# A change to a kernel

A Trainium2 kernel in raw Bass. Each change is traced through the code before it is run; then its result is given, and at the end why.

## The kernel

This version passes the check below. Parts that the changes do not touch are left out, as marked.

~~~python
from contextlib import ExitStack
import concourse.bass as bass
from concourse import mybir
ALU = mybir.AluOpType
ACT = mybir.ActivationFunctionType
AX = mybir.AxisListType
F32 = mybir.dt.float32
F32R = mybir.dt.float32r
BF16 = mybir.dt.bfloat16
I32 = mybir.dt.int32
P = 128
B, S, D = 8, 512, 128
TOK = B * S
TPC = S // P
TILES = TOK // P
H, HD = 16, 8
E = 8
# ... lines 18 to 29 left out
def macaron(nc, x, alpha, w_qkv0, bias_rows0, wo0, wo0_t, wfc0, router0, expert_bias, up0, down0,
            w_qkv1, wo1, router1, up1, down1, out, stop_after=99):
    ctx = ExitStack()
    with ctx:
        def sb(name, shape, dt=F32, stack=ctx):
            return stack.enter_context(nc.sbuf_tensor(name, shape, dt))
        def sem(name):
            return ctx.enter_context(nc.semaphore(name))
        ps = ctx.enter_context(nc.psum_tensor("ps", [P, 8, 512], F32))
        X = sb("X", [P, TILES, D])
        XT = sb("XT", [P, TOK])
# ... lines 41 to 43 left out
        before = sb("before", [P, P], BF16)
        ones_b = sb("ones_b", [P, P], BF16)
        ones_f = sb("ones_f", [P, P])
        half_neg = sb("half_neg", [P, TPC])
        rw = [sb("rw0", [P, E]), sb("rw1", [P, E])]
        ebias = sb("ebias", [P, 2, E])
        logits = sb("logits", [P, TILES, E])
        cw = sb("cw", [P, B, E, TPC])
        gated = sb("gated", [P, 1])
        rows = nc.dram_tensor("weight_rows", (2 * B, E // 2 * S), F32).ap()
# ... lines 54 to 58 left out
        xn = sb("xn", [P, TPC, D])
        xT_c = sb("xT_c", [P, S])
        alpha_s = sb("alpha_s", [P, 1])
        col = sb("col", [P, 24])
# ... lines 63 to 68 stand in the diff
        bar = sem("phase_barrier")
        stored = sem("stored")
        step = sem("route_step")
        names = ["P", "F0a", "A0", "F0b", "F1a", "A1", "F1b"]
        sems = {}
        for n in names:
            kinds = ["tr_done", "xt_copied", "lg_done", "lg_copied", "var_ready", "rstd_ready", "xn_ready"]
# ... lines 76 to 79 left out
            if n == "P":
                kinds.append("split_done")
            if n[0] == "F":
                kinds += ["split_done", "up_done", "pre_done", "hi_done", "lo_done", "down_done", "y_copied", "y_back", "x_added"]
# ... lines 84 to 92 left out
            sems[n] = {k: sem(f"{n}_{k}") for k in kinds}
        ENGINES = 4
        LAG, RING, SLOTS = (4, 5), (5, 8), (4, 8)
# ... lines 96 to 103 left out
        def norm_stats_vector(eng, s, i, c):
# ... lines 105 to 111 left out
            eng.tensor_scalar(var_eps[:, :], mv[:, :, 1], EPS, None, ALU.add).then_inc(s["var_ready"], 1)
        def norm_apply_vector(eng, s, i, c):
            eng.wait_ge(s["rstd_ready"], i + 1)
            eng.wait_ge(s["tr_done"], i + 1)
            for t in range(TPC):
                last = eng.tensor_scalar(xn[:, t, :], X[:, bass.ds(TPC * c + t, 1), :].rearrange("p a d -> p (a d)"),
                                         mv[:, t, 0:1], rstd[:, t:t + 1], ALU.subtract, ALU.mult)
            last.then_inc(s["xn_ready"], 1)
        def norm_logits_vector(eng, s, i, c, lay, bank=7):
            eng.wait_ge(s["lg_done"], i + 1)
            lg = ps[:, bank, 0:TPC * E].rearrange("p (t e) -> p t e", e=E)
            dst = logits[:, bass.ds(TPC * c, TPC), :]
            eng.tensor_tensor(dst, lg, ebias[:, lay, :].unsqueeze(1).to_broadcast([P, TPC, E]),
                              ALU.add).then_inc(s["lg_copied"], 1)
        def norm_gpsimd(eng, s, i):
            eng.wait_ge(s["var_ready"], i + 1)
            eng.tensor_tensor(rstd[:, :], var_eps[:, :], half_neg[:, :], ALU.pow).then_inc(s["rstd_ready"], 1)
        def norm_turn_tensor(eng, s, i, bank=6):
            eng.wait_ge(s["xn_ready"], i + 1)
            eng.wait_ge(s["xt_copied"], 2 * i + 2)
            for t in range(TPC):
# ... lines 133 to 139 stand in the diff
                                  start=True, stop=True)
            last.then_inc(s["lg_done"], 1)
        def norm_scalar(eng, s, i, c, lay, bank=6):
            eng.wait_ge(s["tr_done"], i + 2)
            if lay is not None:
                eng.wait_ge(s["lg_copied"], i + 1)
            eng.activation(xT_c[:, :], ps[:, bank, :], ACT.Copy).then_inc(s["xt_copied"], 1)
            eng.activation(XT[:, bass.ds(c * S, S)], ps[:, bank, :], ACT.Copy).then_inc(s["xt_copied"], 1)
        def norm_credits_tensor(eng, s):
            eng.sem_inc(s["tr_done"], 1)
        def norm_credits_scalar(eng, s):
            eng.sem_inc(s["xt_copied"], 2)
# ... lines 152 to 178 left out
                chunk(2 * k + 1, 1, 2)
        def split_gpsimd(eng, s, XS, c, p):
            hi, lo = XS[:, p, 0, :], XS[:, p, 1, :]
            xt = XT[:, bass.ds(c * S, S)]
# ... lines 183 to 189 stand in the diff
                norm_credits_tensor(eng, s)
            eng.sem_inc(s["y_back"], 1)
            def up(c, p, done, j):
                e, hb = divmod(j, HB)
                n = c * N + j
                if j == 0:
                    eng.wait_ge(s["split_done"], c + 1)
                if done * N + j >= 4 // G:
                    eng.wait_ge(s["prod_done"] if lay == 0 else s["pre_done"], n + 1 - 4 // G)
                for g in range(G):
                    bank = (j * G + g) % 4
                    cols = slice((hb * G + g) * P, (hb * G + g + 1) * P)
                    eng.matmul(ps[:, bank, :], w_lo[:, e, cols], XS[:, p, 0, :], start=True, stop=False)
                    eng.matmul(ps[:, bank, :], w_hi[:, e, cols], XS[:, p, 1, :], start=False, stop=False)
                    last = eng.matmul(ps[:, bank, :], w_hi[:, e, cols], XS[:, p, 0, :], start=False, stop=True)
                last.then_inc(s["up_done"], 1)
            def down(c, p, done, j):
                e, hb = divmod(j, HB)
                n = c * N + j
                if lay == 0:
                    eng.wait_ge(s["lo_done"], n + 1)
                elif on_pool(j):
# ... lines 212 to 217 stand in the diff
                eng.matmul(y, dn_lo[:, e, hb, :], hi, start=(j == 0), stop=False)
                eng.matmul(y, dn_hi[:, e, hb, :], lo, start=False, stop=False)
                eng.matmul(y, dn_hi[:, e, hb, :], hi, start=False, stop=(j == N - 1)).then_inc(s["down_done"], 1)
            def turn_back(c, p):
                eng.wait_ge(s["y_copied"], c)
                for t in range(TPC):
                    last = eng.transpose(ps[:, 4 + p, t * P:(t + 1) * P], yT[:, t * P:(t + 1) * P], ident[:, :])
                last.then_inc(s["y_back"], 1)
            def chunk(c, p, done):
                for j in range(N):
# ... lines 228 to 232 left out
                    if done:
# ... lines 234 to 237 left out
                        if nxt in (0, 1) and j == at["score"]:
                            norm_logits_tensor(eng, s, c - 1, nxt)
# ... lines 240 to 245 left out
        def copy_y_scalar(eng, s, N, yT, c, p):
            eng.wait_ge(s["down_done"], c * N)
            eng.wait_ge(s["y_back"], c)
            eng.activation(yT[:, :], ps[:, 4 + p, :], ACT.Copy).then_inc(s["y_copied"], 1)
        def gated_scalar(eng, s, h, hl, yT, nxt):
            U, HB, G = ffn_shape(0)
# ... lines 252 to 258 stand in the diff
                    eng.wait_ge(s["prod_done"], n + 1)
                else:
                    eng.wait_ge(s["weighed"], c * (E * HB) + j - NSH * HB + 1)
                if done * N + j >= slots:
                    eng.wait_ge(s["down_done"], n - slots + 1)
                eng.activation(hl[:, 0, j % slots, :], h[:, j % ring, :], ACT.Copy).then_inc(s["hi_done"], 1)
            def chunk(c, p, done):
                for j in range(N):
                    n = c * N + j
                    eng.wait_ge(s["up_done"], n + 1)
                    if done * N + j >= ring:
                        eng.wait_ge(s["lo_done"], n - ring + 1)
                    eng.activation(h[:, j % ring, :], ps[:, (j * G) % 4, :], ACT.Silu).then_inc(s["pre_done"], 1)
# ... lines 272 to 286 left out
        def squared_scalar(eng, s, h, hl, yT, nxt):
            U, HB, G = ffn_shape(1)
# ... lines 289 to 291 left out
            def chunk(c, p, done):
                for j in range(N):
# ... lines 294 to 297 left out
                    if not on_pool(j):
# ... lines 299 to 301 left out
                        eng.activation(hl[:, 0, j % slots, :], z, ACT.Copy).then_inc(s["hi_done"], 1)
# ... lines 303 to 311 left out
        def add_y_vector(eng, s, c, p):
            eng.wait_ge(s["y_back"], c + 1)
            x_c = tiles_of(c - 1)
            eng.tensor_tensor(x_c, x_c, ps[:, 4 + p, :].rearrange("p (t d) -> p t d", d=D), ALU.add).then_inc(s["x_added"], 1)
# ... lines 316 to 324 left out
        def gated_vector(eng, s, h, hl, nxt):
            U, HB, G = ffn_shape(0)
# ... lines 327 to 329 left out
            def rest(c, j):
                eng.wait_ge(s["hi_done"], c * N + j + 1)
                eng.tensor_tensor(hl[:, 1, j % slots, :], h[:, j % ring, :], hl[:, 0, j % slots, :].bitcast(F32),
                                  ALU.subtract).then_inc(s["lo_done"], 1)
            def chunk(c, p, done):
                for j in range(N):
                    z = h[:, j % ring, :]
                    eng.wait_ge(s["pre_done"], c * N + j + 1)
                    eng.tensor_tensor(z, z, ps[:, (j * G + 1) % 4, :], ALU.mult).then_inc(s["prod_done"], 1)
# ... lines 339 to 350 left out
        def squared_vector(eng, s, h, hl, cwb, loads, nxt):
            U, HB, G = ffn_shape(1)
# ... lines 353 to 355 left out
            def rest(c, j):
                eng.wait_ge(s["hi_done"], c * own_part(N) + own_part(j + 1))
                eng.tensor_tensor(hl[:, 1, j % slots, :], h[:, j % ring, :], hl[:, 0, j % slots, :].bitcast(F32),
                                  ALU.subtract).then_inc(s["lo_done"], 1)
            def chunk(c, p, done):
                for j in range(N):
# ... lines 362 to 369 left out
                    eng.wait_ge(s["up_done"], n + 1)
                    eng.scalar_tensor_tensor(out=h[:, j % ring, :], in0=ps[:, j % 4, :], scalar=0.0,
                                             in1=cwb[:, j // HB, :], op0=ALU.max, op1=ALU.mult).then_inc(s["pre_done"], 1)
# ... lines 373 to 384 left out
            if nxt != "end":
                norm_vector(eng, s, B - 1, B - 1, nxt)
        def gated_gpsimd(eng, s, XS, h, cwb, loads, nxt):
# ... lines 388 to 395 stand in the diff
                    z = h[:, j % ring, :]
                    if r % (E * HB // 2) == 0:
                        eng.wait_ge(weights_in[2 * r // (E * HB)], 16 * (loads + c + 1))
                    eng.wait_ge(s["prod_done"], c * N + j + 1)
                    eng.tensor_tensor(z, z, cwb[:, r // HB, :], ALU.mult).then_inc(s["weighed"], 1)
# ... lines 401 to 403 left out
            if nxt != "end":
                norm_gpsimd(eng, s, B - 1)
        def squared_gpsimd(eng, s, XS, h, hl, nxt):
# ... lines 407 to 414 stand in the diff
                        continue
                    n = c * N + j
                    z, hi, lo = h[:, j % ring, :], hl[:, 0, j % slots, :], hl[:, 1, j % slots, :]
# ... lines 418 to 423 left out
                    eng.tensor_tensor(lo, z, hi.bitcast(F32), ALU.subtract).then_inc(s["lo_pool"], 1)
# ... lines 425 to 429 left out
        def gate_gpsimd(eng):
            eng.tensor_tensor(gated[:, :], half_neg[:, 0:1], half_neg[:, 0:1], ALU.mult)
            eng.drain()
        def weights_sync(eng, s, lay, cw_t, cwb, turned, n):
            used, each = (s["weighed"], E * HB0) if lay == 0 else (s["pre_done"], E * HB1)
            eng.wait_ge(step, turned)
            eng.dma_start(rows_view, cw_t[:, :, :]).then_inc(weights_out, 16)
            eng.wait_ge(weights_out, 16 * (n + 1))
            for c in range(B):
                for half in range(2):
                    if c > 0:
                        eng.wait_ge(used, (c - 1) * each + (half + 1) * each // 2)
# ... lines 442 to 455 stand in the diff
                eng.drain()
                eng.tensor_reduce(m[:, 2, :], work[:, 1], AX.X, ALU.max)
                eng.drain()
                eng.tensor_tensor(oh[:, k], work[:, 1], be(m[:, 2, :]), ALU.is_equal)
                eng.drain()
                if k == 0:
                    eng.scalar_tensor_tensor(out=work[:, 2].rearrange("p t e -> p (t e)"),
                                             in0=oh[:, 0].rearrange("p t e -> p (t e)"), scalar=NEG,
                                             in1=logits[:, :, :].rearrange("p t e -> p (t e)"),
# ... lines 465 to 481 stand in the diff
                t3 = ps[:, 1, :].rearrange("p (k e t) -> p k e t", k=2, e=E)
# ... lines 483 to 491 stand in the diff
                eng.drain()
                for k in range(2):
                    eng.tensor_tensor(rank[:, k], cum[:, :, k * TILES:(k + 1) * TILES].rearrange("p e t -> p t e"),
# ... lines 495 to 515 stand in the diff
            if lay == 1:
                eng.wait_ge(step, n + 3)
                rhs = oh_b[:, :, :, :].rearrange("p k e t -> p (k e t)")
                eng.matmul(ps[:, 0, :], before[:, :], rhs, start=True, stop=True)
                eng.matmul(ps[:, 1, :], ones_b[:, :], rhs, start=True, stop=True).then_inc(step, 1)
        def turn_weights_tensor(eng, m0):
            eng.wait_ge(step, m0 + 1)
            flat = cw[:, :, :, :].rearrange("p c e t -> p (c e t)")
            for k in range(2):
                last = eng.transpose(ps[:, 6, k * P:(k + 1) * P], flat[:, k * P:(k + 1) * P], ident[:, :])
            last.then_inc(step, 1)
        def keep_weights_scalar(eng, cw_t, m0, lay):
            eng.wait_ge(step, m0 + 2)
            eng.activation(cw_t[:, :, :], ps[:, 6, 0:2 * P].rearrange("p (k q) -> p k q", k=2),
                           ACT.Copy if lay == 0 else ACT.Sqrt).then_inc(step, 1)
        ROUTE_STEPS = [6, 7]
        def route_buffers(scratch, oh_b):
            taken = [0]
            def b(*shape):
                n = 1
                for k in shape:
                    n *= k
                flat = scratch[:, taken[0]:taken[0] + n]
                taken[0] += n
                if len(shape) == 2:
# ... lines 541 to 547 stand in the diff
        def run(name, body):
            with nc.Block() as block:
                body(block)
        OUT = 7
# ... lines 552 to 557 left out
        def tail_steps(s, lay, rows_of, on, oT, rden, bank=OUT):
            def turn_out_tensor(eng, n, t):
                eng.wait_ge(s["ot_copied"], TPC * n)
                eng.wait_ge(s["on_ready"], TPC * n + t)
                for g in range(4):
                    last = eng.transpose(ps[:, bank, g * P:(g + 1) * P], rows_of(t, g), ident[:, :])
                last.then_inc(s["on_tr"], 1)
            def divide_vector(eng, n, t):
# ... lines 566 to 569 left out
                eng.tensor_tensor(on[:, t, :].rearrange("p (h d) -> p h d", d=HD), v[:, :, 0:HD],
                                  rden.unsqueeze(2).to_broadcast([P, H, HD]), ALU.mult).then_inc(s["on_ready"], 1)
# ... lines 572 to 576 left out
            def copy_back_scalar(eng, n):
                eng.wait_ge(s["oT_tr"], n)
                eng.activation(oT[:, :], ps[:, bank, :], ACT.Copy).then_inc(s["oT_ready"], 1)
# ... lines 580 to 585 left out
            def residual_vector(eng, n, chunk):
                eng.wait_ge(s["o_done"], n)
                x_c = tiles_of(chunk)
                eng.tensor_tensor(x_c, x_c, ps[:, bank, :].rearrange("p (t d) -> p t d", d=D),
                                  ALU.add).then_inc(s["x_added"], 1)
# ... lines 591 to 599 left out
        with ExitStack() as st:
# ... lines 601 to 609 left out
            def body(block):
                s = sems["P"]
                @block.sync
                def _(eng):
# ... lines 614 to 617 left out
                    eng.dma_start(ebias[:, 0, :], expert_bias.to_broadcast([P, E])).then_inc(load["small"], 16)
# ... lines 619 to 652 left out
                def _(eng):
                    eng.wait_ge(consts_ready, 2)
                    for c in range(B + 1):
                        if c < B:
                            eng.wait_ge(s["xn_ready"], c + 1)
                            if c >= 6:
                                eng.wait_ge(s["xt_copied"], c - 5)
# ... lines 660 to 664 left out
                        if c > 0:
                            eng.wait_ge(s["xt_copied"], c)
# ... lines 667 to 670 left out
                    eng.matmul(ps[:, 6, 0:D], wo_t[:, :], wfc[:, :], start=True, stop=True).then_inc(step, 1)
                    barrier(eng, 0)
                @block.scalar
                def _(eng):
                    for c in range(B):
                        eng.wait_ge(s["tr_done"], c + 1)
                        eng.activation(XT[:, c * S:(c + 1) * S], ps[:, c % 6, :], ACT.Copy).then_inc(s["xt_copied"], 1)
                    eng.wait_ge(load["up0"], 16)
                    eng.activation(up0_hi[:, :, :].rearrange("p u n -> p (u n)"), stage[:, :],
                                   ACT.Copy).then_inc(s["split_done"], 1)
                    eng.wait_ge(step, 1)
# ... lines 682 to 684 left out
                def _(eng):
                    eng.wait_ge(load["x"], 16)
                    for c in range(B):
# ... lines 688 to 694 left out
                        eng.tensor_scalar(var_0[:, tiles[0]:tiles[0] + TPC], mv_0[:, tiles[0]:tiles[0] + TPC, 1], EPS,
                                          None, ALU.add).then_inc(s["var_ready"], 1)
# ... lines 697 to 707 left out
                    eng.wait_ge(s["split_done"], 1)
# ... lines 709 to 715 left out
        def ffn_phase(name, lay, nxt):
            s = sems[name]
            n0, b0 = state["step"], state["bar"]
            state["step"] += ROUTE_STEPS[lay]
            state["bar"] += 1
            U, HB, G = ffn_shape(lay)
            number = ["F0a", "F0b", "F1a", "F1b"].index(name)
            load_number = 2 if name == "F1b" else 1
            m0 = n0 + 3 + lay
            w_hi, w_lo = (up0_hi, up0_lo) if lay == 0 else (up1_hi, up1_lo)
            with ExitStack() as st:
                XS = sb(f"{name}_xs", [P, 2, 2, S], F32R, st)
                h = sb(f"{name}_h", [P, RING[lay], S], F32, st)
                hl = sb(f"{name}_hl", [P, 2, SLOTS[lay], S], F32R, st)
                yT = sb(f"{name}_yT", [P, S], F32, st)
                cw_t = sb(f"{name}_cw_t", [P, 2, P], F32, st)
                oh_b = sb(f"{name}_r_ohb", [P, 2, E, TILES], BF16, st)
                dn_hi = sb(f"{name}_dn_hi", [P, U, HB, D], F32R, st)
                dn_lo = sb(f"{name}_dn_lo", [P, U, HB, D], F32R, st)
                if lay == 0:
                    dn_raw = dn0
                    scratch = dn1[:, :, :, :].rearrange("p u b d -> p (u b d)")
                else:
                    dn_raw = dn1
                    scratch = sb(f"{name}_cwb", [P, E * S], F32, st)[:, :]
                cwb = scratch.rearrange("p (e q) -> p e q", e=E)
                buf = route_buffers(scratch, oh_b)
                def body(block):
                    w_raw = h[:, :, :].rearrange("p n q -> p (n q)")
                    w_top, w_rest = (a[:, :, :].rearrange("p u n -> p (u n)") for a in (w_hi, w_lo))
                    @block.sync
                    def _(eng):
                        if lay == 1:
                            eng.wait_ge(bar, ENGINES * b0)
                            eng.dma_start(w_raw, up1).then_inc(load["up1"], 16)
                            eng.dma_start(dn1[:, :, :, :], down1).then_inc(load["dn1"], 16)
                        weights_sync(eng, s, lay, cw_t, cwb, m0 + 3, number)
                    @block.tensor
                    def _(eng):
                        route_tensor(eng, buf, n0, lay)
# ... lines 756 to 772 stand in the diff
                        else:
                            squared_scalar(eng, s, h, hl, yT, nxt)
# ... lines 775 to 781 stand in the diff
                            squared_vector(eng, s, h, hl, cwb, B * number, nxt)
                        barrier(eng, b0)
# ... lines 784 to 795 stand in the diff
                            squared_gpsimd(eng, s, XS, h, hl, nxt)
                        barrier(eng, b0)
                run(name, body)
        def window(t):
            lo, hi = max(0, t * P - HALO), min(S, t * P - HALO + WIN)
            return lo, hi, lo - (t * P - HALO), hi - (t * P - HALO)
        def attn0():
# ... lines 803 to 805 left out
            TURNED = 3 * TPC
            BEHIND, LAST = 8, 10
            TURN, OUT0, SPARE = 3, 6, 7
            s = sems[name]
            b0, n0 = state["bar"], state["step"]
            state["bar"] += 1
            state["step"] += 5
            with ExitStack() as st:
# ... lines 814 to 836 left out
                pad_ready = sem("A0_pad_ready")
# ... lines 838 to 845 left out
                def body(block):
                    @block.gpsimd
                    def _(eng):
# ... lines 849 to 877 left out
                        def spread(number, g):
                            eng.wait_ge(s["taken"], number + 1)
# ... lines 880 to 884 left out
                        def values(c, done, m):
                            if done:
                                eng.wait_ge(s["pv_done"], UNITS * (c - 1) + 13 + m)
                            eng.tensor_tensor(VA[:, m, :, 0:HD], v_new[:, m, :].rearrange("p (h d) -> p h d", d=HD),
                                              bv[:, :].rearrange("p (h d) -> p h d", d=HD),
                                              ALU.add).then_inc(s["va_ready"], 1)
# ... lines 891 to 919 left out
                    def _(eng):
                        norm_credits_scalar(eng, s)
                        eng.preload_act_table(ACT.Exp)
                        eng.activation(col[:, 17:18], alpha_s[:, :], ACT.Exp, scale=-1.0).then_inc(step, 1)
                        eng.wait_ge(step, n0 + 3)
                        eng.activation(col[:, 22:23], ps[:, 0, 0:1], ACT.Exp, scale=-1.0).then_inc(step, 1)
                        def input_scalar(chunk):
                            eng.activation(xa[:, :], XT[:, bass.ds(chunk * S, S)], ACT.Copy).then_inc(s["xs_ready"], 1)
                        def take_v(k):
# ... lines 929 to 931 left out
                            eng.activation(v_new[:, :, :].rearrange("p t d -> p (t d)"), ps[:, SPARE, :],
                                           ACT.Copy).then_inc(s["v_taken"], 1)
                        def take_turned(number, dst):
                            eng.wait_ge(s["qk_tr"], number + 1)
                            eng.activation(dst, ps[:, TURN, :], ACT.Copy).then_inc(s["taken"], 1)
                        def take_shifted(number, dst):
                            eng.wait_ge(s["qk_tr"], number + 1)
# ... lines 939 to 942 left out
                        def weights(c, u):
                            m, n = u % 4, UNITS * c + u
                            _, _, w0, w1 = window(m)
                            for i in range(2):
# ... lines 947 to 949 left out
                                eng.activation(PT[:, m, i, :, w0:w1], two(4 + i, w0, w1),
                                               ACT.Exp).then_inc(s["exp_done"], 1)
                        def copy_out(c, g):
                            eng.wait_ge(s["pv_done"], UNITS * c + 4 * g + 4)
                            eng.wait_ge(s["on_tr"], TPC * (c + 1))
                            eng.activation(OT[:, g, :], ps[:, OUT0, :], ACT.Copy).then_inc(s["ot_copied"], 1)
# ... lines 956 to 958 left out
                        def chunk(c, p, done):
                            first = done == 0
                            for n in range(UNITS):
# ... lines 962 to 968 left out
                                number = 2 + TURNED * c + group_turn(n)
# ... lines 970 to 973 left out
                                if n % 4 == 2:
                                    if first and g == 0:
                                        eng.wait_ge(s["qk_tr"], number + 1)
# ... lines 977 to 1008 left out
                    def _(eng):
# ... lines 1010 to 1049 left out
                        eng.drain().then_inc(step, 1)
                        def take_q(k):
# ... lines 1052 to 1054 left out
                            eng.scalar_tensor_tensor(out=qs[:, 0],
# ... lines 1056 to 1058 left out
                                                     op0=ALU.mult, op1=ALU.add).then_inc(s["qs_ready"], 1)
                        def take_k(k):
# ... lines 1061 to 1063 left out
                            eng.tensor_tensor(qs[:, 1], ps[:, SPARE, :].rearrange("p (t d) -> p t d", d=D),
                                              bk[:, :].unsqueeze(1).to_broadcast([P, TPC, D]),
                                              ALU.add).then_inc(s["qs_ready"], 1)
# ... lines 1067 to 1112 left out
                    def _(eng):
                        norm_credits_tensor(eng, s)
                        eng.sem_inc(s["on_tr"], TPC)
                        eng.wait_ge(step, n0 + 2)
                        eng.matmul(ps[:, 0, 0:1], ones_f[:, :], col[:, 20:21], start=True, stop=True).then_inc(step, 1)
# ... lines 1118 to 1122 left out
                        def turn(number, src, g):
                            eng.wait_ge(s["taken"], number)
# ... lines 1125 to 1175 left out
                        eng.wait_ge(step, n0 + 5)
# ... lines 1177 to 1179 left out
                        def chunk(c, p, done):
                            first = done == 0
                            for n in range(UNITS):
# ... lines 1183 to 1195 left out
                                number = 2 + TURNED * c + group_turn(n)
# ... lines 1197 to 1202 left out
                                if n % 4 == 2:
                                    if g > 0:
                                        eng.wait_ge(s["m_ready"], c * HALVES + 8 * g)
                                        turn(number, QA[:, p], g - 1)
                                    elif not first:
                                        eng.wait_ge(s["m_ready"], c * HALVES)
                                        turn(number, QA[:, 1 - p], 3)
                                    else:
                                        eng.wait_ge(s["taken"], number)
# ... lines 1212 to 1219 left out
                                    if done == 2:
                                        eng.wait_ge(s["x_added"], c - 1)
                                    project(2)
                                if n == 3:
                                    eng.wait_ge(s["v_taken"], c + 1)
                                    norm_turn_tensor(eng, s, c, SPARE)
                                if n == 5:
                                    norm_logits_tensor(eng, s, c, nxt, SPARE)
                                if n == 6:
                                    eng.wait_ge(s["lg_copied"], c + 2)
                                    eng.wait_ge(s["xs_ready"], c + 2)
                                    project(0)
                                if n == 7:
                                    eng.wait_ge(s["qs_ready"], 2 * (c + 1) + 1)
                                    project(1)
# ... lines 1235 to 1244 left out
                        for n in range(LAST):
# ... lines 1246 to 1248 left out
                                turn(2 + TURNED * B, QA[:, 1], 3)
                            if n < BEHIND:
                                shifted(B - 1, n + UNITS - BEHIND, 2 + TURNED * B + 1 if n == 4 else None)
                            if n == 3:
                                eng.wait_ge(s["x_added"], B - 1)
                                norm_turn_tensor(eng, s, B, SPARE)
                            if n == 5:
                                norm_logits_tensor(eng, s, B, nxt, SPARE)
                        eng.wait_ge(s["lg_copied"], B + 2)
                        for t in range(TPC):
                            turn_out(eng, B, t)
                        turn_back(eng, B)
                        project_out(eng, B)
                        eng.wait_ge(s["x_added"], B)
                        norm_turn_tensor(eng, s, B + 1, SPARE)
                        norm_logits_tensor(eng, s, B + 1, nxt, SPARE)
                        barrier(eng, b0)
                run(name, body)
        def attn1():
            name, lay, nxt = "A1", 1, 1
            s = sems[name]
            b0 = state["bar"]
            state["bar"] += 1
# ... lines 1272 to 1280 left out
            with ExitStack() as st:
                def ab(n, shape, dt=F32):
                    return sb(f"{name}_{n}", shape, dt, st)
                oT = ab("oT", [P, S])
# ... lines 1285 to 1296 left out
                TURN = 3
# ... lines 1298 to 1313 left out
                pad_ready = sem("A1_pad_ready")
# ... lines 1315 to 1331 left out
                def load_rows_gpsimd(eng, c):
                    eng.wait_ge(s["k_done"], c + 1)
                    gate(eng)
                    eng.tensor_copy(xa[:, :], XT[:, bass.ds(((c + 1) % B) * S, S)]).then_inc(s["xa_ready"], 1)
                def load_values_gpsimd(eng, c, first):
# ... lines 1337 to 1339 left out
                    eng.tensor_copy(xT_c[:, :], XT[:, bass.ds(c * S, S)]).then_inc(s["xv_ready"], 1)
                def take_q_vector(eng, k, bank):
# ... lines 1342 to 1348 left out
                    eng.tensor_tensor(QA[:, :, 16:24], q3, QA[:, :, 0:8].bitcast(F32),
                                      ALU.subtract).then_inc(s["q_taken"], 1)
# ... lines 1351 to 1353 left out
                def take_k_vector(eng, k, bank):
# ... lines 1355 to 1361 left out
                    eng.scalar_tensor_tensor(out=KA[:, :, 8:16], in0=k3, scalar=-2.0, in1=KA[:, :, 0:8].bitcast(F32),
                                             op0=ALU.mult, op1=ALU.subtract).then_inc(s["k_taken"], 1)
# ... lines 1364 to 1366 left out
                def take_v_vector(eng, k, bank):
                    eng.wait_ge(s["v_done"], k + 1)
                    eng.wait_ge(s["pvh_done"], k * PAIRS + 1)
                    eng.tensor_copy(VA[:, 0:TPC * H * VC].rearrange("p (h r) -> p h r", r=VC)[:, :, 0:HD],
                                    rows_of_bank(bank)).then_inc(s["v_taken"], 1)
# ... lines 1372 to 1420 left out
                def turned_vector(eng, k, i, bank=ROWS):
                    eng.wait_ge(s["qk_tr"], k * TURNS + i + 1)
                    eng.tensor_copy((QT, KT)[i % 2][:, i // 2, :], ps[:, bank, :]).then_inc(s["turned"], 1)
# ... lines 1424 to 1436 left out
                def add_back_vector(eng, n, chunk):
                    eng.wait_ge(s["o_done"], n)
                    eng.tensor_tensor(xa[:, :].rearrange("p (t d) -> p t d", d=D), tiles_of(chunk),
                                      ps[:, ROWS, :].rearrange("p (t d) -> p t d", d=D), ALU.add).then_inc(s["x_added"], 1)
# ... lines 1441 to 1447 left out
                    eng.tensor_scalar(var_eps[:, :], mv[:, :, 1], EPS, None, ALU.add).then_inc(s["var_ready"], 1)
# ... lines 1449 to 1459 left out
                    eng.tensor_copy(xT_c[:, :], ps[:, ROWS, :]).then_inc(s["xt_copied"], 1)
# ... lines 1461 to 1473 left out
                def body(block):
                    @block.gpsimd
                    def _(eng):
# ... lines 1477 to 1486 left out
                        def add(c, m, h):
# ... lines 1488 to 1543 left out
                    def _(eng):
# ... lines 1545 to 1549 left out
                        def main(c, m, first):
# ... lines 1551 to 1564 left out
                            def burst(g, after):
                                n0 = 8 * g
# ... lines 1567 to 1630 left out
                    def _(eng):
# ... lines 1632 to 1651 left out
                        def main(c, m, first):
# ... lines 1653 to 1673 left out
                            def burst(g, after):
                                n0 = 8 * g
# ... lines 1676 to 1842 left out
~~~

## The check

Each version is built for the chip and then run in the instruction-level simulator with its race detector on. The run must end, and the outputs must be finite and agree with the reference within bounds. A version can fail by a data race, a semaphore race, a deadlock, NaN or inf, wrong values, a read of memory that it has not written, or a refusal by the build. The simulator fills memory that was never written with NaN and refuses most reads of bytes that still belong to an earlier tile.

## Change 1, to the kernel above

~~~diff
--- before.py
+++ after.py
@@ -63,6 +63,7 @@
         load = {k: sem(f"load_{k}") for k in ("x", "up0", "up1", "rest", "small", "dn1")}
         up1_top, up1_split = sem("up1_top"), sem("up1_split")
         dn_top, dn_split = sem("dn_top"), sem("dn_split")
+        xs_top, restart_ready = sem("xs_top"), sem("restart_ready")
         weights_out = sem("weights_out")
         weights_in = [sem("weights_in0"), sem("weights_in1")]
         consts_ready = sem("consts_ready")
@@ -132,8 +133,8 @@
             for t in range(TPC):
                 last = eng.transpose(ps[:, bank, t * P:(t + 1) * P], xn[:, t, :], ident[:, :])
             last.then_inc(s["tr_done"], 1)
-        def norm_logits_tensor(eng, s, i, lay, bank=7):
-            eng.wait_ge(s["xt_copied"], 2 * i + 4)
+        def norm_logits_tensor(eng, s, i, lay, bank=7, copies=1):
+            eng.wait_ge(s["xt_copied"], 2 * i + 2 + copies)
             eng.wait_ge(s["lg_copied"], i + 1)
             for t in range(TPC):
                 last = eng.matmul(ps[:, bank, t * E:(t + 1) * E], xT_c[:, t * P:(t + 1) * P], rw[lay][:, :],
@@ -183,7 +184,7 @@
             eng.tensor_copy(hi, xt)
             eng.drain()
             eng.tensor_tensor(lo, xt, hi.bitcast(F32), ALU.subtract).then_inc(s["split_done"], 1)
-        def ffn_tensor(eng, s, lay, XS, hl, yT, w_hi, w_lo, dn_hi, dn_lo, nxt):
+        def ffn_tensor(eng, s, lay, XS, hl, yT, w_hi, w_lo, dn_hi, dn_lo, nxt, number):
             U, HB, G = ffn_shape(lay)
             N, lag, slots, at = U * HB, LAG[lay], SLOTS[lay], AT[lay]
             if nxt != "end":
@@ -212,6 +213,8 @@
                     eng.wait_ge(s["lo_pool"], c * pool_part(N) + pool_part(j + 1))
                 else:
                     eng.wait_ge(s["lo_done"], c * own_part(N) + own_part(j + 1))
+                if j == 0 and done == 0:
+                    eng.wait_ge(dn_split, number + 1)
                 if j == 0 and done == 2:
                     eng.wait_ge(s["x_added"], c - 1)
                 y, hi, lo = ps[:, 4 + p, :], hl[:, 0, j % slots, :], hl[:, 1, j % slots, :]
@@ -252,7 +255,6 @@
             N, slots, ring, at = U * HB, SLOTS[0], RING[0], AT[0]
             if nxt != "end":
                 norm_credits_scalar(eng, s)
-            eng.preload_act_table(ACT.Silu)
             def top(c, done, j):
                 n = c * N + j
                 if j < NSH * HB:
@@ -388,8 +390,7 @@
             U, HB, G = ffn_shape(0)
             N, ring, at = U * HB, RING[0], AT[0]
             def chunk(c, p, done):
-                if done:
-                    eng.wait_ge(s["up_done"], c * N)
+                eng.wait_ge(s["up_done"], c * N if done else 1)
                 split_gpsimd(eng, s, XS, (c + 1) % B, 1 - p)
                 for j in range(NSH * HB, N):
                     r = j - NSH * HB
@@ -407,8 +408,7 @@
             U, HB, G = ffn_shape(1)
             N, slots, ring, at = U * HB, SLOTS[1], RING[1], AT[1]
             def chunk(c, p, done):
-                if done:
-                    eng.wait_ge(s["up_done"], c * N)
+                eng.wait_ge(s["up_done"], c * N if done else 1)
                 split_gpsimd(eng, s, XS, (c + 1) % B, 1 - p)
                 for j in range(N):
                     if not on_pool(j):
@@ -442,14 +442,16 @@
                     eng.dma_start(cwb[:, half * (E // 2):(half + 1) * (E // 2), :].rearrange("p e q -> p (e q)"),
                                   rows[2 * c + half:2 * c + half + 1, :].to_broadcast([P, E // 2 * S]))\
                         .then_inc(weights_in[half], 16)
-        def route_vector(eng, buf, n, lay, m0):
-            work, oh, oh_b, m, ex, pr, rank, tot, cum, incr = buf
+        def route_vector(eng, buf, n, lay, n_restart):
+            work, oh, oh_b, m, ex, pr, rank, tot, cum, restart = buf
             def be(a):
                 return a.unsqueeze(2).to_broadcast([P, TILES, E])
             src = logits
             for k in range(2):
                 eng.tensor_reduce(m[:, k, :], src[:, :, :], AX.X, ALU.max)
                 eng.drain()
+                if k == 1:
+                    eng.tensor_tensor(ex[:, 0, :], m[:, 1, :], m[:, 0, :], ALU.subtract).then_inc(step, 1)
                 eng.tensor_tensor(work[:, 0], src[:, :, :], be(m[:, k, :]), ALU.is_equal)
                 eng.drain()
                 eng.tensor_tensor(work[:, 1], work[:, 0], incr[:, :].unsqueeze(1).to_broadcast([P, TILES, E]), ALU.mult)
@@ -465,17 +467,19 @@
                                              op0=ALU.mult, op1=ALU.add)
                     eng.drain()
                     src = work[:, 2]
-            eng.tensor_tensor(ex[:, 0, :], m[:, 1, :], m[:, 0, :], ALU.subtract).then_inc(step, 1)
-            for k in range(2):
-                eng.tensor_copy(oh_b[:, k].rearrange("p e t -> p t e"), oh[:, k])
+            if lay == 1:
+                for k in range(2):
+                    eng.tensor_copy(oh_b[:, k].rearrange("p e t -> p t e"), oh[:, k])
             eng.drain().then_inc(step, 1)
             eng.wait_ge(step, n + 3)
-            eng.tensor_scalar(ex[:, 2, :], ex[:, 1, :], 1.0, None, ALU.add)
+            eng.tensor_scalar(ex[:, 2, :], ex[:, 1, :], 1.0, 2.0, ALU.add, ALU.mult)
             eng.drain()
             eng.reciprocal(pr[:, 0, :], ex[:, 2, :])
             eng.drain()
             eng.tensor_tensor(pr[:, 1, :], ex[:, 1, :], pr[:, 0, :], ALU.mult)
             eng.drain()
+            for k in range(2):
+                eng.tensor_tensor(work[:, k], oh[:, k], be(pr[:, k, :]), ALU.mult)
             if lay == 1:
                 eng.wait_ge(step, n + 4)
                 w3 = ps[:, 0, :].rearrange("p (k e t) -> p k e t", k=2, e=E)
@@ -483,9 +487,9 @@
                 for k in range(2):
                     eng.tensor_copy(tot[:, :, k, :], t3[:, k])
                 eng.drain()
-                for e in range(E):
-                    eng.tensor_tensor_scan(cum[:, e, :], ones_f[:, 0:2 * TILES], tot[:, e].rearrange("p k t -> p (k t)"),
-                                           0.0, ALU.mult, ALU.add)
+                eng.wait_ge(restart_ready, n_restart)
+                eng.tensor_tensor_scan(cum[:, :, :].rearrange("p e n -> p (e n)"), restart[:, 0, :],
+                                       tot[:, :, :, :].rearrange("p e k t -> p (e k t)"), 0.0, ALU.mult, ALU.add)
                 eng.drain()
                 eng.tensor_tensor(cum[:, :, :], cum[:, :, :], tot[:, :, :, :].rearrange("p e k t -> p e (k t)"),
                                   ALU.subtract)
@@ -495,21 +499,17 @@
                                       w3[:, k].rearrange("p e t -> p t e"), ALU.add)
                 eng.drain()
                 for k in range(2):
-                    eng.scalar_tensor_tensor(out=oh[:, k].rearrange("p t e -> p (t e)"),
+                    eng.scalar_tensor_tensor(out=work[:, k].rearrange("p t e -> p (t e)"),
                                              in0=rank[:, k].rearrange("p t e -> p (t e)"), scalar=float(CAP),
-                                             in1=oh[:, k].rearrange("p t e -> p (t e)"), op0=ALU.is_lt, op1=ALU.mult)
-                eng.drain()
-            for k in range(2):
-                eng.tensor_tensor(work[:, k], oh[:, k], be(pr[:, k, :]), ALU.mult)
+                                             in1=work[:, k].rearrange("p t e -> p (t e)"), op0=ALU.is_lt, op1=ALU.mult)
             eng.drain()
-            eng.tensor_tensor(work[:, 2], work[:, 0], work[:, 1], ALU.add)
-            eng.drain()
-            eng.tensor_scalar(cw[:, :, :, :].rearrange("p c e t -> p c t e"),
-                              work[:, 2].rearrange("p (c t) e -> p c t e", t=TPC), 0.5, None, ALU.mult)
+            eng.tensor_tensor(cw[:, :, :, :].rearrange("p c e t -> p c t e"),
+                              work[:, 0].rearrange("p (c t) e -> p c t e", t=TPC),
+                              work[:, 1].rearrange("p (c t) e -> p c t e", t=TPC), ALU.add)
             eng.drain().then_inc(step, 1)
         def route_scalar(eng, buf, n):
             ex = buf[4]
-            eng.wait_ge(step, n + 2)
+            eng.wait_ge(step, n + 1)
             eng.activation(ex[:, 1, :], ex[:, 0, :], ACT.Exp).then_inc(step, 1)
         def route_tensor(eng, buf, n, lay):
             oh_b = buf[2]
@@ -541,7 +541,7 @@
                     return flat.rearrange("p (a b) -> p a b", a=shape[0])
                 return flat.rearrange("p (a b c) -> p a b c", a=shape[0], b=shape[1])
             return [b(3, TILES, E), b(2, TILES, E), oh_b, b(3, TILES), b(3, TILES), b(2, TILES), b(2, TILES, E),
-                    b(E, 2, TILES), b(E, 2 * TILES), incr]
+                    b(E, 2, TILES), b(E, 2 * TILES), b(1, E * 2 * TILES)]
         out_w1 = sb("out_w1", [P, D])
         qkv_w1_s = sb("qkv_w1_s", [P, 3 * D])
         incr = sb("incr", [P, E])
@@ -756,17 +756,23 @@
                         turn_weights_tensor(eng, m0)
                         if lay == 1:
                             eng.wait_ge(up1_split, load_number)
-                        eng.wait_ge(dn_split, number + 1)
-                        ffn_tensor(eng, s, lay, XS, hl, yT, w_hi, w_lo, dn_hi, dn_lo, nxt)
+                        ffn_tensor(eng, s, lay, XS, hl, yT, w_hi, w_lo, dn_hi, dn_lo, nxt, number)
                         barrier(eng, b0)
                     @block.scalar
                     def _(eng):
+                        eng.preload_act_table(ACT.Exp)
+                        eng.activation(XS[:, 0, 0, :], XT[:, 0:S], ACT.Copy).then_inc(xs_top, 1)
+                        if lay == 0:
+                            eng.activation(dn_hi[:, :, :, :], dn_raw[:, :, :, :], ACT.Copy).then_inc(dn_top, 1)
+                        route_scalar(eng, buf, n0)
                         if lay == 1:
+                            eng.preload_act_table(ACT.Sqrt)
                             eng.wait_ge(load["up1"], 16 * load_number)
                             eng.activation(w_top, w_raw, ACT.Copy).then_inc(up1_top, 1)
                             eng.wait_ge(load["dn1"], 16 * load_number)
-                        eng.activation(dn_hi[:, :, :, :], dn_raw[:, :, :, :], ACT.Copy).then_inc(dn_top, 1)
-                        route_scalar(eng, buf, n0)
+                            eng.activation(dn_hi[:, :, :, :], dn_raw[:, :, :, :], ACT.Copy).then_inc(dn_top, 1)
+                        else:
+                            eng.preload_act_table(ACT.Silu)
                         keep_weights_scalar(eng, cw_t, m0, lay)
                         if lay == 0:
                             gated_scalar(eng, s, h, hl, yT, nxt)
@@ -775,7 +781,16 @@
                         barrier(eng, b0)
                     @block.vector
                     def _(eng):
-                        route_vector(eng, buf, n0, lay, m0)
+                        route_vector(eng, buf, n0, lay, load_number)
+                        eng.wait_ge(xs_top, number + 1)
+                        eng.tensor_tensor(XS[:, 0, 1, :], XT[:, 0:S], XS[:, 0, 0, :].bitcast(F32),
+                                          ALU.subtract).then_inc(s["split_done"], 1)
+                        if lay == 1:
+                            eng.wait_ge(up1_top, load_number)
+                            eng.tensor_tensor(w_rest, w_raw, w_top.bitcast(F32), ALU.subtract).then_inc(up1_split, 1)
+                        eng.wait_ge(dn_top, number + 1)
+                        eng.tensor_tensor(dn_lo[:, :, :, :], dn_raw[:, :, :, :], dn_hi[:, :, :, :].bitcast(F32),
+                                          ALU.subtract).then_inc(dn_split, 1)
                         if lay == 0:
                             gated_vector(eng, s, h, hl, nxt)
                         else:
@@ -784,12 +799,11 @@
                     @block.gpsimd
                     def _(eng):
                         if lay == 1:
-                            eng.wait_ge(up1_top, load_number)
-                            eng.tensor_tensor(w_rest, w_raw, w_top.bitcast(F32), ALU.subtract).then_inc(up1_split, 1)
-                        split_gpsimd(eng, s, XS, 0, 0)
-                        eng.wait_ge(dn_top, number + 1)
-                        eng.tensor_tensor(dn_lo[:, :, :, :], dn_raw[:, :, :, :], dn_hi[:, :, :, :].bitcast(F32),
-                                          ALU.subtract).then_inc(dn_split, 1)
+                            flags = buf[9][:, 0, :]
+                            eng.memset(flags, 1.0)
+                            eng.drain()
+                            eng.memset(flags.rearrange("p (e n) -> p e n", e=E)[:, :, 0:1], 0.0)
+                            eng.drain().then_inc(restart_ready, 1)
                         if lay == 0:
                             gated_gpsimd(eng, s, XS, h, cwb, B * number, nxt)
                         else:
@@ -1224,7 +1238,7 @@
                                     eng.wait_ge(s["v_taken"], c + 1)
                                     norm_turn_tensor(eng, s, c, SPARE)
                                 if n == 5:
-                                    norm_logits_tensor(eng, s, c, nxt, SPARE)
+                                    norm_logits_tensor(eng, s, c, nxt, SPARE, 2)
                                 if n == 6:
                                     eng.wait_ge(s["lg_copied"], c + 2)
                                     eng.wait_ge(s["xs_ready"], c + 2)
@@ -1253,7 +1267,7 @@
                                 eng.wait_ge(s["x_added"], B - 1)
                                 norm_turn_tensor(eng, s, B, SPARE)
                             if n == 5:
-                                norm_logits_tensor(eng, s, B, nxt, SPARE)
+                                norm_logits_tensor(eng, s, B, nxt, SPARE, 2)
                         eng.wait_ge(s["lg_copied"], B + 2)
                         for t in range(TPC):
                             turn_out(eng, B, t)
@@ -1261,7 +1275,7 @@
                         project_out(eng, B)
                         eng.wait_ge(s["x_added"], B)
                         norm_turn_tensor(eng, s, B + 1, SPARE)
-                        norm_logits_tensor(eng, s, B + 1, nxt, SPARE)
+                        norm_logits_tensor(eng, s, B + 1, nxt, SPARE, 2)
                         barrier(eng, b0)
                 run(name, body)
         def attn1():
~~~

### Trace

1. Hunks in order.
 - New semaphores `xs_top`, `restart_ready`.
 - `norm_logits_tensor` waits `xt_copied >= 2*i+2+copies`; default copies=1, attn0 passes 2.
 - `ffn_tensor` takes `number`; the `dn_split` wait moves into `down` at j == 0 and done == 0.
 - The Silu preload leaves `gated_scalar`.
 - Both gpsimd chunks wait `up_done >= 1` in the first trip.
 - `route_vector`: the `ex` difference is issued earlier, its `oh_b` copy becomes lay 1 only, the 0.5 factor is folded into the `ex[:, 2]` step, one scan replaces E scans with a `restart` mask, and the tail is rewritten.
 - `route_scalar` waits n+1 instead of n+2.
 - `route_buffers` slot 9 becomes a 512-element buffer.
 - The phase body moves the hi split of chunk 0 to scalar, the lo splits to vector, and the flags memsets to gpsimd.

2. Name `incr` in `route_vector`. The tuple was unpacked as `..., cum, incr = buf`; it is now `restart`, while `incr[:, :]` is still read in `work[:, 1]`. `incr = sb("incr", [P, E])` is defined in `macaron` after `route_buffers`, and `route_vector` is a nested function of the same scope. Its remaining code has no assignment to `incr`, so the closure resolves it at call time to the same tensor. Closed.

3. Step counts. `ROUTE_STEPS = [6, 7]`. For lay 0, with base n: the `ex` difference makes n+1, `eng.drain().then_inc` n+2, Exp n+3, the final drain n+4, transposes n+5, keep n+6. `m0 = n0+3`: `turn_weights_tensor` waits m0+1 = n+4, keep waits m0+2 = n+5, sync waits m0+3 = n+6. Consistent.
 For lay 1 the matmul adds one, giving n+7 in total, with m0 = n+4.

4. Can increments now swap? Exp waits n+1, which the `ex` subtraction alone supplies. Vector later increments at its drain. Exp's increment and the drain's increment can arrive in either order, giving n+2 then n+3. Waits at n+3 come from vector (after its own drain) and, in lay 1, from tensor. Tensor needs `oh_b`: n+3 requires n+1, Exp and drain, all three, since no other increment is available before. In lay 1 vector's n+4 needs the matmul too, because the matmul itself waits n+3. No wait at exactly n+2 remains: `route_scalar` moved to n+1. So every threshold is met by one set of increments. The order of n+2 and n+3 varies but nobody waits on n+2. Closed.

5. Does the n+1 increment carry completed data? The subtraction reads `m[:, 0]` and `m[:, 1]`, both drained after their reduces in k order, and the increment rides on the subtraction itself. The Trainium skill's PSUM page says engine-attached updates fire on completion. Exp reads `ex[:, 0]` and writes `ex[:, 1]`. Vector's next use of `ex` is after n+3. Closed.

6. Second pass with k == 1: is `m[:, 2]` free, and does the k loop still drain `oh`? `oh[:, k]` is written, then `eng.drain()`. The drain before the wait closes `oh` for later reads. In lay 0 the `oh_b` copies vanish; the only reader of `oh_b` is the lay 1 matmul. Closed.

7. The factor. `ex2 = (ex1 + 1)*2`, pr0 = 1/(2(1+e)), pr1 = e times that: half of the former values, which replaces the last multiply by 0.5. In lay 1 the Sqrt is taken of the same 0.5-scaled `cw`. Equal up to rounding.

8. Tail ordering. `pr[:, 1]` is drained, then `work[:, k] = oh*pr` for k 0, 1. Earlier readers of `work[:, 0..2]` have been drained. In lay 1 the next reader of `work[:, k]` is the `scalar_tensor_tensor` after several drains, in place over the same pattern. `eng.drain()` follows and `cw` adds the two. In lay 0 the drain follows the two multiplies directly, from the context line `eng.drain()`. Rank versus CAP multiplies weight rather than one-hot: the same result. rank itself was computed from lines 488 to 494, partly left out; does any use `oh` after modification? `oh` is now unmodified, so no harm. Lay 1's rank never used the modified one.

9. The single scan. State is `restart*prev + tot` in order (e, then k, t). `cum` shape is (E, 2*TILES) = (8, 64), flat 512. `tot` is (E, 2, TILES) with `"p e k t -> p (e k t)"`, contiguous, 512. `restart` is b(1, 512): is the rank-2 branch used? `len(shape) == 2` gives `p (a b)` with a=1, so `restart[:, 0, :]` is [P, 512]. Mask 0 at the first of each 64 resets: 0*prev + tot = tot. Finite prev. Initial 0.0. Correct.

10. Scratch sum in lay 1: TILES = 32. work 768, oh 512, m 96, ex 96, pr 64, rank 512, tot 512, cum 512, restart 512: total 3584 elements. Lay 1 scratch is E*S = 4096. Lay 0 uses dn1 flat: its size is U*HB*D with values not printed for `ffn_shape(1)`. The old total was 3072. If dn1 has U=8, HB=HB1, D=128, HB1 of 4 gives 4096; `LAG`, `up1` being staged in `h` of 8*512 = 4096 columns supports U*HB*P = 4096, so N = 32 and dn1 is 32*128 = 4096. Fits.

11. Who writes `restart` and when? Gpsimd memsets 1.0, drains, memsets the strided zeros, drains with increment. Vector waits `restart_ready >= load_number`: F1a is 1, F1b is 2, one increment per lay 1 phase. In lay 0 the wait is inside `if lay == 1`. Does the flags region conflict with `cwb` loads into the same scratch? Sync loads `cwb` after step `turned` = m0+3, after vector's route ends and keep is done, so after the scan. Does the memset race with an earlier phase? `cwb` of F1a is allocated from the stack; preceding A1 buffers occupy the same bytes. At the phase end `barrier` exists for four engines, and the `nc.Block` ends too. Gpsimd begins with its memset; in F1a the previous phase's writers, scalar, vector, tensor and gpsimd, are joined by `barrier(eng, b0)`, whose body is left out. The sync engine explicitly waits `bar, ENGINES*b0`, so barrier presumably waits for all engines. Earlier gpsimd's `split_gpsimd(…XS…)` in lay 0 also wrote newly allocated XS at once in old code with no more waiting. Outstanding DMAs at the boundary: `cwb` loads in F0b end before use. Closed on the printed lines.

12. XS split of chunk 0. Scalar writes `XS[:, 0, 0, :]` F32R from `XT[:, 0:S]`. XT chunk 0 was written by the previous phase. Vector waits `xs_top >= number+1` (number 0..3, one increment per phase), writes `XS[:, 0, 1, :]`, increments `split_done` to 1. Tensor's `up` waits `split_done >= c+1` = 1 for c = 0 and reads both halves; the hi half is ordered through vector's wait. Closed for data.

13. Semaphore order on `split_done`: gpsimd used to be the only incrementer. Now vector gives the first, gpsimd the rest. Gpsimd's first chunk waits `up_done >= 1`, which needs tensor's first `up`, which waited for `split_done >= 1`. So gpsimd's increment to 2 follows vector's. Closed. Does the wait deadlock? Tensor's first up needs only split, `up1_split` and routing, none from gpsimd's chunk. For lay 0 `dn_split` now comes from vector before `gated_vector`. Tensor's `down` at j == 0 with done == 0 waits `dn_split`. Vector supplies it before its chunk; no dependence on tensor beyond route. Closed.

14. `dn_split` wait condition. `done == 0` holds in the first trip; line `chunk(2*k+1, 1, 2)` shows later ones use 2, and a chunk(0, 0, 0) first is consistent with the `done == 2` test. If later trips have done 1 the wait already happened. Do all `down` j == 0 calls of the first chunk have done == 0? The delayed downs with lag pass through left-out lines 228 to 232; j = 0 of chunk 0 is issued at trip j = lag inside chunk 0 with done 0. Closed.

15. Lay 0 scratch versus dn_lo. Route in lay 0 uses dn1 as scratch; dn_raw is `dn0`. No overlap. In lay 1, `dn_raw = dn1` is loaded by sync after the bar; vector's dn_lo read of dn1 follows `dn_top`, itself after `load["dn1"]`. Scalar route order: Exp before the dn1 wait; fine. Later F0b scratch dn1, then F1a loads dn1 after bar. Closed.

16. `h` in lay 1 is `w_raw`; vector splits it, then `squared_vector` overwrites `h` in order on the same queue. The first write `h[:, j % ring]` waits `up_done`, which needs tensor's `up1_split`. Gpsimd's own `h` use follows `pre_done`. Closed. In `gated_scalar`, Silu's `h` write is after `up_done`; no weights there.

17. xT_c with copies=1. `norm_logits_tensor` needs xT_c from the first of two increments, `2*i+3`. Credits give 2, iteration i first copy makes 2i+3. The next overwrite of xT_c at i+1 waits `lg_copied >= i+1`; credits for `lg_copied`: the tensor wait is i+1, so it has a credit of 1, and logits of iteration i make i+2. Scalar at i+1 waits `lg_copied >= i+2`, so safe. The second activation reads bank 6 while logits go to bank 7: a different bank. Next transposes into bank 6 wait `xt_copied >= 2*i+2` for i+1, i.e. 2i+4, both copies. In attn0 the bank is SPARE for both transpose and logits, hence copies=2, kept at all three calls. Attn1 uses `norm_logits` where? Its vector copy `xT_c` increments `xt_copied` once at line 1460, with left-out companions; any `norm_logits_tensor` call of A1 on its own bank is in left-out lines and not in the diff.

18. That gap needs weighing: A1 has `nxt = 1`, and if it calls `norm_logits_tensor(..., ROWS)` with the default, the wait drops by one. In A1 the first increment printed, on vector, writes xT_c from `ROWS`. Lines left out do not settle who makes the second copy. With logits in ROWS, a copy from ROWS to XT could still be reading. The printed lines do not show such a call.

19. ffn's logits for nxt = 0/1 use bank 7 by default: `nxt in (0, 1) and j == at["score"]`, bank 7, transposes bank 6. Elsewhere ps bank 6 is used by turn_weights, long done. Closed.

20. ACT tables. The Exp preload precedes Copy, which every set contains per the ScalarE page, then Silu or Sqrt preloads; keep uses Copy with Silu's set, and Sqrt in lay 1. Squared then uses Copy. Legal.

21. New operands. The `dn_hi` F32R write on ScalarE matches the former line; vector lo with `.bitcast(F32)` in SBUF is legal; memset strided on gpsimd in SBUF is legal; four-dimensional `cw` output existed before. Gpsimd's memset to zeros follows a drain on the same partitions. The `in0`/`in1` of the cw add have `p c t e` dims, equal to the rearranged output. Vector's `XT[:, 0:S]` minus `XS`: both start at partition 0.

22. Forecast. No printed line leaves a fault. The riskiest new access is gpsimd's `split_done` after vector's, closed by `eng.wait_ge(s["up_done"], c * N if done else 1)`; the residual doubt is A1's left-out call of step 18. A pass is expected.

Verdict before the run: it passes the check (chance of passing: 77 in 100).

### Result

The version passed the check. It also gave the right result on a Trainium2 chip.

## Why change 1 passed

A near version failed with a data race:

~~~text
PsumBankConflict: PSUM bank conflict (core 0): PE WRITE(ps) and the earlier Activation READ(ps) both use PSUM bank 7, partitions 0-31, and nothing orders them: the earlier instruction is Activation instruction #887 and engine PE is only synchronized with Activation instructions through #886.
Prior Instruction I-4462 : ACT Activation out=[dt.float32@XT_set+3584:[[4096, 128], [1, 512]]] in=[dt.float32@ps_set+3584:[[4096, 128], [1, 512]], 0, 1, 0] func=ActivationFunctionType.Copy  update:S[A0_xt_copied]++1
[cut]
~~~

From that version to this one:

~~~diff
--- before.py
+++ after.py
@@ -134,6 +134,6 @@
                 last = eng.transpose(ps[:, bank, t * P:(t + 1) * P], xn[:, t, :], ident[:, :])
             last.then_inc(s["tr_done"], 1)
-        def norm_logits_tensor(eng, s, i, lay, bank=7):
-            eng.wait_ge(s["xt_copied"], 2 * i + 3)
+        def norm_logits_tensor(eng, s, i, lay, bank=7, copies=1):
+            eng.wait_ge(s["xt_copied"], 2 * i + 2 + copies)
             eng.wait_ge(s["lg_copied"], i + 1)
             for t in range(TPC):
@@ -1239,5 +1239,5 @@
                                     norm_turn_tensor(eng, s, c, SPARE)
                                 if n == 5:
-                                    norm_logits_tensor(eng, s, c, nxt, SPARE)
+                                    norm_logits_tensor(eng, s, c, nxt, SPARE, 2)
                                 if n == 6:
                                     eng.wait_ge(s["lg_copied"], c + 2)
@@ -1268,5 +1268,5 @@
                                 norm_turn_tensor(eng, s, B, SPARE)
                             if n == 5:
-                                norm_logits_tensor(eng, s, B, nxt, SPARE)
+                                norm_logits_tensor(eng, s, B, nxt, SPARE, 2)
                         eng.wait_ge(s["lg_copied"], B + 2)
                         for t in range(TPC):
@@ -1276,5 +1276,5 @@
                         eng.wait_ge(s["x_added"], B)
                         norm_turn_tensor(eng, s, B + 1, SPARE)
-                        norm_logits_tensor(eng, s, B + 1, nxt, SPARE)
+                        norm_logits_tensor(eng, s, B + 1, nxt, SPARE, 2)
                         barrier(eng, b0)
                 run(name, body)
~~~

The fragile place is the reduced wait in `norm_logits_tensor`. `norm_scalar` reads the transposed bank twice: first into `xT_c`, then into `XT`, each adding 1 to `xt_copied`. With the credit of 2, iteration i brings the count to 2i+3 and then 2i+4. The FFN phases transpose into bank 6 and put logits in bank 7, so one copy (2i+3) is enough.

In `attn0` both use `SPARE`, which is 7, so the logits overwrite what the second copy still reads. There `norm_logits_tensor(eng, s, c, nxt, SPARE, 2)` and its two sister calls wait for 2i+4.

The near version waited `2 * i + 3` everywhere. Its message names an Activation read of `ps_set+3584` (7 × 512, bank 7) into `XT_set+3584` (chunk 7), signalling `A0_xt_copied`. PE is synchronized only through #886, likely the `xT_c` copy, one short of #887. Only the wait of `norm_logits_tensor` differs between the two versions, so the PE write is one that this wait guards, a logits matmul. Which call it was is not printed; chunk 7, `B - 1`, would fit the `B + 1` call.

The deciding rule is the message's: PE write and Activation read of one bank and quadrant need an order. The Trainium skill's PSUM page agrees, listing that pair as a collision on the chip. The near version on a chip: not run.

The trace in hindsight. The forecast was right. Step 17 decided it: "the bank is SPARE for both transpose and logits, hence copies=2", with 2i+3 and 2i+4 recounted correctly. Step 22 named the `split_done` handover as riskiest; the near run points to the step 17 place, which was already closed.

These remarks are false, and none changes the verdict. Step 11 puts A1 before F1a, but `names` puts F0b before F1a and A1 before F1b. Step 8 calls lines 488 to 494 partly left out, but all of them stand in the listing or the diff. Step 17 first says that the overwrite of `xT_c` at i+1 waits `lg_copied >= i+1`; the wait is i+2, as its later sentence says. The sums hold: step 3's n+6 and n+7, step 10's 3584 of 4096 elements.

Step 10's lay 0 size, step 11's `barrier` body, step 14's first `chunk` call and step 18 rested on left-out lines or inference. The pass settles for the checker the A1 doubt of step 18, the lay 0 space and the phase boundary. The chip's right result shows no harm in that run.

To carry over. When a wait on a counter of several PSUM reads is lowered to the first read, check at each call whether the write that follows targets the same bank. A shared bank and quadrant needs the count of the last read or another wait that implies it; a separate bank needs from this counter only the count of the data it consumes.
